# A change to a kernel

A Trainium2 kernel in raw Bass. Each change is traced through the code before it is run; then its result is given, and at the end why.

## The inputs

From the reference program:

~~~python
kernel_name = 'mk_gnn_preln_d4_gnn_r32_c6fd5d'
~~~

The reference program's inputs, by name, type and shape:

~~~text
x: float32 [3125, 64]
src: int32 [103125]
dst: int32 [103125]
edge_attr_64: float32 [103125, 64]
edge_attr_64_n2: float32 [103125, 64]
edge_type_8: int32 [103125]
edge_weight: float32 [103125]
L0_gnn_W_self: float32 [2, 64, 64]
L0_gnn_W_neigh: float32 [2, 64, 64]
L0_gnn_b_neigh: float32 [2, 64]
L1_gnn_a_mu0: float32 [64]
L1_gnn_a_ls0: float32 [64]
L1_gnn_a_mu1: float32 [64]
L1_gnn_a_ls1: float32 [64]
L1_gnn_W0: float32 [64, 64]
L1_gnn_b0: float32 [64]
L1_gnn_W1: float32 [64, 64]
L1_gnn_b1: float32 [64]
L2_gnn_W1l: float32 [64, 320]
L2_gnn_b1l: float32 [320]
L2_gnn_W1r: float32 [64, 320]
L2_gnn_b1r: float32 [320]
L2_gnn_att1: float32 [5, 64]
L2_gnn_bias1: float32 [64]
L2_gnn_W2l: float32 [64, 320]
L2_gnn_b2l: float32 [320]
L2_gnn_W2r: float32 [64, 320]
L2_gnn_b2r: float32 [320]
L2_gnn_att2: float32 [5, 64]
L2_gnn_bias2: float32 [64]
L2_gnn_Wfc: float32 [64, 64]
L2_gnn_bfc: float32 [64]
L3_gnn_W1: float32 [8, 64, 64]
L3_gnn_Q1: float32 [8, 64, 4]
L3_gnn_K1: float32 [8, 64, 4]
L3_gnn_b1: float32 [64]
L3_gnn_W2: float32 [8, 64, 64]
L3_gnn_Q2: float32 [8, 64, 4]
L3_gnn_K2: float32 [8, 64, 4]
L3_gnn_b2: float32 [64]
~~~

## The kernel

This version passes the check below. Parts that the changes do not touch are left out, as marked.

~~~python
import concourse.bass as bass
from concourse import mybir
from concourse.alu_op_type import AluOpType as ALU
from contextlib import ExitStack
F32 = mybir.dt.float32
BF16 = mybir.dt.bfloat16
I32 = mybir.dt.int32
ACT = mybir.ActivationFunctionType
AX = mybir.AxisListType.X
P = 128
N = 3125
E = 103125
D = 64
# ... lines 14 to 16 left out
NCH = 832
NT = 7
NS = NT * P
EP = 125
HALF = 8
U = 2 * HALF
TURNS = NCH // U
NG = NS // HALF
MROWS = E // C + 2
BANK = 512
R = 8
HA = 5
HR = 4
# ... lines 30 to 33 left out
FAR = -1e30
SRC, SRC_TYPE, BLOCK, DLOC, WEIGHT, SRC_LO, SRC_HI, TYPE = range(8)
assert NCH * C >= E + NB * C and NCH % U == 0 and NS >= NCH
def build(nc, io, out):
    ctx = ExitStack()
    with ctx:
        phase = [0]
        def sb(name, shape, dt=F32, stack=ctx):
            return stack.enter_context(nc.sbuf_tensor(f"{name}_{phase[0]}", shape, dt))
# ... lines 43 to 55 left out
        X = sb("X", [BN, NB, D])
# ... lines 57 to 103 left out
        with st:
# ... lines 105 to 122 left out
            be = sb("be", [P, 2, NT], F32, st)
# ... lines 124 to 146 left out
            with nc.Block() as block:
# ... lines 148 to 214 left out
                def _(pe):
# ... lines 216 to 219 left out
                    for k in range(2):
                        last = nc.tensor.transpose(ps_row[0:NT, k * P:(k + 1) * P], be[:, k, :], ident[:, :])
                    last.then_inc(s_rowsT, 1)
                    pe.wait_ge(s_slotA, 1)
                    for a in range(NREC):
                        if a >= 2:
                            pe.wait_ge(s_slotC, a - 1)
                        for t in range(NT):
                            last = nc.tensor.transpose(ps_turn[:, a % 2, t * P:(t + 1) * P], fin[:, a, t, :], ident[:, :])
                        last.then_inc(s_slotT, 1)
                @block.scalar
                def _(act):
                    act.wait_ge(s_rowsT, 1)
                    nc.scalar.activation(rows7[:, :, :], ps_row[0:NT, 0:2 * P].rearrange("t (k c) -> t k c", k=2),
                                         ACT.Copy).then_inc(s_rowsC, 1)
                    for a in range(NREC):
                        act.wait_ge(s_slotT, a + 1)
                        dest = rec[:, :, a, :] if a in (SRC, SRC_TYPE, BLOCK) else rec[:, :, a, :].bitcast(F32)
                        nc.scalar.activation(dest, ps_turn[:, a % 2, 0:NS].rearrange("p (g e) -> p g e", e=HALF), ACT.Copy).then_inc(s_slotC, 1)
                    act.wait_ge(s_x, 16 * 39)
                    for k in (1, 3):
                        last = nc.scalar.activation(e_ls[:, k, :], e_ls[:, k, :], ACT.Exp)
                    last.then_inc(s_slotC, 1)
# ... lines 243 to 352 left out
                    def _(act):
                        norm(act, None, "scalar", tiles)
                    @block.vector
                    def _(dve):
                        norm(None, dve, "vector", tiles)
            n_norm[0] += 1
        class Counted:
            def __init__(self, name, credit=0):
                self.sem, self.base, self.credit = sem(name), 0, credit
            def at(self, n):
                return self.base + self.credit + n
            def over(self, n):
                self.base += self.credit + n
# ... lines 366 to 368 left out
        loaded = [Counted(f"loaded_{h}") for h in range(2)]
        attr_loaded = [Counted(f"attr_loaded_{j}") for j in range(U)]
        msg_made = Counted("messages_made")
        onehot_made = Counted("onehots_made")
        chunk_done = Counted("chunks_done", U)
# ... lines 374 to 403 left out
        def make_onehots(dve, stage_f, S, h):
            return nc.vector.tensor_tensor(
                S[:, HALF * h:HALF * (h + 1), :], pos[:, 0:BN].unsqueeze(1).to_broadcast([P, HALF, BN]),
                stage_f[:, h, DLOC, :].unsqueeze(2).to_broadcast([P, HALF, BN]), ALU.is_equal)
# ... lines 408 to 410 left out
        def sum_chunk(ps_sum, S, j, M, width, block):
            return nc.tensor.matmul(ps_sum[0:BN, bass.ds(block * P, width)], S[:, j, :], M,
                                    start=False, stop=True, skip_group_check=True)
# ... lines 414 to 422 left out
        def dense(cat, k, pieces, take, before=None, after=None, sp_program=None, between=None, pool_program=None):
            phase[0] += 1
            es = ExitStack()
            with es:
# ... lines 427 to 429 left out
                with nc.Block() as block:
                    @block.vector
                    def _(dve):
                        if before is not None:
                            before(dve)
                        dve.sem_inc(dense_ready.sem, 1)
                        for b in range(NB):
                            dve.wait_ge(multiplied_b.sem, multiplied_b.at(b + 1))
                            take(dve, b, ps_o[0:BN, b % 2, :, :]).then_inc(taken_b.sem, 1)
                            if between is not None:
                                between(dve, b)
                        if after is not None:
                            dve.wait_ge(taken_b.sem, taken_b.at(NB))
                            after(dve)
                    @block.tensor
                    def _(pe):
# ... lines 446 to 451 left out
                        for b in range(NB):
# ... lines 453 to 457 left out
                            for n, w in enumerate(pieces):
                                last = nc.tensor.matmul(ps_o[0:BN, b % 2, n, 0:w.shape[1]], catT[0:k, b % 2, 0:BN], w,
# ... lines 460 to 462 left out
                    def _(act):
                        for b in range(NB):
                            act.wait_ge(turned_b.sem, turned_b.at(b + 1))
                            if b >= 2:
                                act.wait_ge(multiplied_b.sem, multiplied_b.at(b - 1))
                            nc.scalar.activation(catT[0:k, b % 2, 0:BN], ps_t[0:k, b % 2, 0:BN], ACT.Copy).then_inc(copied_b.sem, 1)
                    if sp_program is not None:
                        @block.sync
                        def _(sp):
                            sp_program(sp)
                    if pool_program is not None:
                        @block.gpsimd
                        def _(pool):
                            pool_program(pool)
# ... lines 477 to 488 left out
                def _(sp):
                    sp.dma_start(node_table.rearrange("(b p) f -> p b f", p=BN), tile).then_inc(written, 16)
                    sp.wait_ge(written, 16)
        def weighted_sums(SUM, hist):
            phase[0] += 1
            es = ExitStack()
            with es:
                stage = sb("stage", [P, 2, R, HALF], I32, es)
                stage_f = stage[:, :, :, :].bitcast(F32)
                G = sb("gathered_rows", [P, U, D], F32, es)
                M = sb("messages", [P, U, D + 1], F32, es)
                S = sb("onehots", [P, U, BN], F32, es)
# ... lines 501 to 504 left out
                ps_sum = pb("ps_sum", [P, 7 * BANK], F32, es)
# ... lines 506 to 508 left out
                with nc.Block() as block:
                    @block.sync
                    def _(sp):
                        with sp.Fori(0, TURNS) as i:
                            for h in range(2):
                                stage_half(sp, stage, i, h)
                        if hist:
                            sp.wait_ge(hist_made, 1)
                            sp.dma_start(hist_dram.rearrange("(h l) -> l h", l=P), HIST[:, :],
                                         allow_slow_non_contiguous=True).then_inc(hist_stored, 16)
                            sp.wait_ge(hist_stored, 16)
                            sp.dma_start(deg_out[:, :], hist_dram[0:N].rearrange("(b p) -> p b", p=BN),
                                         allow_slow_non_contiguous=True).then_inc(hist_loaded, 16)
                            sp.wait_ge(hist_loaded, 16)
                    @block.gpsimd
                    def _(pool):
                        gather_loop(pool, stage, G, D, node_table, SRC)
                    @block.scalar
                    def _(act):
                        with act.Fori(0, TURNS) as i:
                            for h in range(2):
                                act.wait_ge(staged[h].sem, staged[h].at(16 * i + 16))
                                for j in range(HALF * h, HALF * (h + 1)):
                                    act.wait_ge(gathered[j].sem, gathered[j].at(16 * i + 16))
                                    nc.scalar.activation(M[:, j, 0:D], G[:, j, :], ACT.Copy,
                                                         scale=stage_f[:, h, WEIGHT, j % HALF:j % HALF + 1]).then_inc(msg_made.sem, 1)
                    @block.vector
                    def _(dve):
                        v = nc.vector
                        v.memset(zero[:, :], 0.0)
                        v.memset(M[:, :, D:D + 1], 1.0).then_inc(ready, 1)
                        with dve.Fori(0, TURNS) as i:
                            for h in range(2):
                                dve.wait_ge(staged[h].sem, staged[h].at(16 * i + 16))
                                if hist:
                                    for tile, field, w in ((Lo, SRC_LO, P), (Hi, SRC_HI, NB)):
# ... lines 545 to 551 stand in the diff
                        link(v.tensor_copy(SUM[:, :, :], sums(ps_sum, D + 1)))
                        if hist:
                            link(v.tensor_copy(deg_in[:, :], SUM[:, :, D]))
                    @block.tensor
                    def _(pe):
                        nc.tensor.nop().then_inc(chunk_done.sem, U)
                        pe.wait_ge(ready, 1)
                        zero_sums(ps_sum, zero, 7)
                        zero_sums(ps_hist, zero, 1)
                        with pe.Fori(0, TURNS) as i:
                            for j in range(U):
# ... lines 563 to 568 left out
                                if j % HALF == 0:
                                    pe.wait_ge(onehot_made.sem, onehot_made.at(2 * i + h + 1))
# ... lines 571 to 573 left out
                                pe.wait_ge(msg_made.sem, msg_made.at(i * U + j + 1))
                                sum_chunk(ps_sum, S, j, M[:, j, :], D + 1, at[j % 4]).then_inc(chunk_done.sem, 1)
                        nc.tensor.matmul(ps_hist[:, 0:1], zero[:, 0:P], zero[:, 0:1], start=False, stop=True,
                                         skip_group_check=True).then_inc(finished, 1)
                for c in (*staged, *gathered):
                    c.over(16 * TURNS)
                msg_made.over(NCH)
                onehot_made.over(2 * TURNS)
                chunk_done.over(NCH)
        def attribute_sums(SUM, attr):
            phase[0] += 1
            es = ExitStack()
            with es:
                stage = sb("stage", [P, 2, R, HALF], I32, es)
                stage_f = stage[:, :, :, :].bitcast(F32)
                G = sb("gathered_rows", [P, U, 2 * D], F32, es)
                A = sb("attributes", [P, U, D], F32, es)
                S = sb("onehots", [P, U, BN], F32, es)
                zero = sb("zero_bank", [P, BANK], F32, es)
                ps_sum = pb("ps_sum", [P, 7 * BANK], F32, es)
                ready, finished = (once(x) for x in ("set_up", "loop_over"))
                with nc.Block() as block:
                    @block.sync
                    def _(sp):
                        with sp.Fori(0, TURNS) as i:
                            for h in range(2):
                                stage_half(sp, stage, i, h)
                                for q in range(0, HALF, 4):
                                    first = nc.values_load_multi_w_load_instructions(
                                        rows[0:1, 1, bass.ds(i * U + HALF * h + q, 4)], engines=[mybir.EngineType.SP],
                                        min_val=0, max_val=E - 1, skip_runtime_bounds_check_because="clipped to E - 1")[1]
                                    for k in range(4):
                                        j = HALF * h + q + k
                                        sp.dma_start(A[:, j, :], attr[bass.ds(first[k], C), :]).then_inc(attr_loaded[j].sem, 16)
                    @block.gpsimd
                    def _(pool):
                        gather_loop(pool, stage, G, D, node_table, SRC)
                    @block.vector
                    def _(dve):
                        v = nc.vector
                        v.memset(zero[:, :], 0.0).then_inc(ready, 1)
# ... lines 615 to 621 stand in the diff
                                    v.tensor_tensor(G[:, j, D:2 * D], G[:, j, 0:D], A[:, j, :], ALU.mult).then_inc(msg_made.sem, 1)
                        dve.wait_ge(finished, 1)
                        link(v.tensor_copy(SUM[:, :, :], sums(ps_sum, 2 * D)))
                    @block.tensor
                    def _(pe):
                        nc.tensor.nop().then_inc(chunk_done.sem, U)
                        pe.wait_ge(ready, 1)
                        zero_sums(ps_sum, zero, 7)
                        with pe.Fori(0, TURNS) as i:
                            for j in range(U):
# ... lines 632 to 637 left out
                                if j % HALF == 0:
                                    pe.wait_ge(onehot_made.sem, onehot_made.at(2 * i + h + 1))
                                pe.wait_ge(msg_made.sem, msg_made.at(i * U + j + 1))
                                sum_chunk(ps_sum, S, j, G[:, j, :], 2 * D, at[j % 4]).then_inc(chunk_done.sem, 1)
                        nc.tensor.matmul(ps_sum[:, 6 * BANK + 3 * P:7 * BANK], zero[:, 0:P], zero[:, 0:P], start=False, stop=True,
                                         skip_group_check=True).then_inc(finished, 1)
                for c in (*staged, *gathered, *attr_loaded):
                    c.over(16 * TURNS)
                msg_made.over(NCH)
                onehot_made.over(2 * TURNS)
                chunk_done.over(NCH)
# ... lines 649 to 690 left out
                def _(dve):
                    v = nc.vector
                    link(v.tensor_scalar(norm_of[:, 0, :], deg_out[:, :], 1.0, None, ALU.max))
                    v.tensor_scalar(norm_of[:, 1, :], deg_in[:, :], 1.0, None, ALU.max).then_inc(roots, 1)
                    dve.wait_ge(roots, 2)
                    link(v.reciprocal(norm_of[:, :, :], norm_of[:, :, :]))
                    for k, deg in enumerate((deg_out, deg_in)):
                        link(v.tensor_scalar(has[:, :], deg[:, :], 0.0, None, ALU.is_gt))
                        link(v.tensor_tensor(norm_of[:, k, :], norm_of[:, k, :], has[:, :], ALU.mult))
                    link(v.tensor_tensor(H[:, :, :], H[:, :, :], bcd(norm_of[:, 0, :]), ALU.mult))
                @block.scalar
                def _(act):
                    act.wait_ge(roots, 1)
                    nc.scalar.activation(norm_of[:, :, :], norm_of[:, :, :], ACT.Sqrt).then_inc(roots, 1)
# ... lines 705 to 728 left out
                def _(act):
                    nc.scalar.activation(H[:, :, :], H[:, :, :], ACT.Exp).then_inc(exps, 1)
                @block.vector
                def _(dve):
                    v = nc.vector
                    dve.wait_ge(exps, 1)
                    link(v.tensor_reduce(red[:, :], H[:, :, :], AX, ALU.add))
                    link(v.reciprocal(red[:, :], red[:, :]))
                    link(v.tensor_tensor(H[:, :, :], H[:, :, :], bcd(red[:, :]), ALU.mult))
                    link(v.tensor_tensor(X[:, :, :], X[:, :, :], H[:, :, :], ALU.add))
        masks_dram = nc.dram_tensor("masks", [P, 4 * NS], F32, kind="Internal").ap()
        row_masks_dram = nc.dram_tensor("row_masks", [HA, 6 * NS], F32, kind="Internal").ap()
        PEN_L, PEN_R, CONT, LAST = range(4)
        ROW_L, ROW_R, ROW_C, LINK_L, LINK_R, LINK_C = range(6)
        def segments_phase():
            phase[0] += 1
            es = ExitStack()
            with es:
# ... lines 747 to 757 left out
                with nc.Block() as block:
# ... lines 759 to 790 left out
                    def _(pe):
                        pe.wait_ge(ends_made, 1)
                        for k in range(2):
                            for t in range(NT):
                                last = nc.tensor.transpose(ps_r[0:HA, k, t * P:(t + 1) * P], ends[:, k, t, :], ident[:, :])
                        last.then_inc(ends_turned, 1)
                        for l in range(2):
                            for k in range(2):
                                for r in range(R):
                                    n = ((l * 2 + k) * R + r) * HR
                                    last = nc.tensor.matmul(ps_w[0:D, n:n + HR], w3t[:, l, r, :], kq[:, l, r, k, :], start=True, stop=True)
                        last.then_inc(products, 1)
                        pe.wait_ge(links_made, 1)
                        for t in range(NT):
                            last = nc.tensor.transpose(ps_c[:, t * HA:(t + 1) * HA], link_n[:, t * P:(t + 1) * P], ident[0:HA, 0:HA])
                        last.then_inc(links_turned, 1)
                    @block.sync
                    def _(sp):
                        sp.wait_ge(masks_made, 1)
                        sp.dma_start(masks_dram, masks[:, :, :, :].rearrange("p m t c -> p (m t c)")).then_inc(masks_stored, 16)
                        sp.dma_start(row_masks_dram, row_m[:, :, :].rearrange("p m c -> p (m c)")).then_inc(masks_stored, 16)
                        sp.wait_ge(masks_stored, 32)
# ... lines 813 to 824 left out
        def softmax_phase(SCORE, heads, leaky, with_self):
            phase[0] += 1
            es = ExitStack()
            with es:
# ... lines 829 to 843 left out
                with nc.Block() as block:
                    @block.sync
                    def _(sp):
                        sp.dma_start(masks[:, :, :].rearrange("p m c -> p (m c)"), masks_dram).then_inc(sm_masks_in.sem, 16)
                        sp.dma_start(row_m[:, :, :].rearrange("p m c -> p (m c)"), row_masks_dram).then_inc(sm_masks_in.sem, 16)
                        sp.wait_ge(sm_masks_in.sem, sm_masks_in.at(32))
                    @block.tensor
                    def _(pe):
                        for n in range(len(fields)):
                            if n >= 2:
                                pe.wait_ge(sm_copied_in.sem, sm_copied_in.at(n - 1))
                            for t in range(NT):
                                last = nc.tensor.transpose(ps_t[:, n % 2, t * P:(t + 1) * P], SCORE[:, t * P:(t + 1) * P, n], ident[:, :])
                            last.then_inc(sm_turned_in.sem, 1)
                        for n, (tile, at) in enumerate(rounds):
                            pe.wait_ge(sm_ends_made.sem, sm_ends_made.at(n + 1))
                            for t in range(NT):
                                last = nc.tensor.transpose(ps_r[0:heads, t * P:(t + 1) * P], by_chunk(tile)[:, :, t, at], ident[:, :])
                            last.then_inc(sm_ends_turned.sem, 1)
                            pe.wait_ge(sm_carry_made.sem, sm_carry_made.at(n + 1))
                            for t in range(NT):
                                last = nc.tensor.transpose(ps_c[:, t * heads:(t + 1) * heads], carry[:, t * P:(t + 1) * P],
# ... lines 866 to 868 left out
                        for n, (tile, h) in enumerate(fields):
                            if n >= 2:
                                pe.wait_ge(sm_copied_out.sem, sm_copied_out.at(n - 1))
                            for t in range(NT):
                                last = nc.tensor.transpose(ps_t[:, n % 2, t * P:(t + 1) * P], tile[:, h, t * P:(t + 1) * P], ident[:, :])
                            last.then_inc(sm_turned_out.sem, 1)
                    @block.scalar
                    def _(act):
                        for n, (tile, h) in enumerate(fields):
                            act.wait_ge(sm_turned_in.sem, sm_turned_in.at(n + 1))
                            nc.scalar.activation(tile[:, h, :], ps_t[:, n % 2, 0:NS], ACT.Copy).then_inc(sm_copied_in.sem, 1)
                        for n, tile in enumerate((A, AS) if with_self else (A,)):
                            act.wait_ge(sm_exp_asked.sem, sm_exp_asked.at(n + 1))
                            nc.scalar.activation(tile[:, :, :], tile[:, :, :], ACT.Exp).then_inc(sm_exp_made.sem, 1)
                        for n in range(len(fields)):
                            act.wait_ge(sm_turned_out.sem, sm_turned_out.at(n + 1))
                            nc.scalar.activation(SCORE[:, :, n], ps_t[:, n % 2, 0:NS], ACT.Copy).then_inc(sm_copied_out.sem, 1)
                    @block.vector
                    def _(dve):
# ... lines 888 to 890 left out
                        def from_left(out_t, in_t, mask, op0, op1, start):
                            for h in range(heads):
                                last = v.tensor_tensor_scan(out_t[:, h, :], masks[:, mask, :], in_t[:, h, :], start, op0, op1)
                            link(last)
                        def from_right(out_t, in_t):
                            for h in range(heads):
                                last = v.tensor_tensor_scan(out_t[:, h, back], masks[:, PEN_R, back], in_t[:, h, back], FAR, ALU.add, ALU.max)
# ... lines 898 to 930 left out
                        if with_self:
                            link(v.tensor_tensor(B[:, :, :], B[:, :, :], AS[:, :, :], ALU.max))
                        v.tensor_tensor(A[:, :, :], A[:, :, :], B[:, :, :], ALU.subtract).then_inc(sm_exp_asked.sem, 1)
                        if with_self:
# ... lines 935 to 942 left out
                        if with_self:
# ... lines 944 to 948 left out
                        if with_self:
                            link(v.tensor_tensor(AS[:, :, :], AS[:, :, :], B[:, :, :], ALU.mult))
                            link(v.tensor_tensor(AS[:, :, :], AS[:, :, :], masks[:, LAST, :].unsqueeze(1).to_broadcast([P, heads, NS]), ALU.mult))
                        dve.sem_inc(sm_out_made.sem, 1)
                sm_masks_in.over(32)
                sm_out_made.over(1)
                for c in (sm_turned_in, sm_copied_in, sm_turned_out, sm_copied_out):
                    c.over(len(fields))
                for c in (sm_exp_asked, sm_exp_made):
                    c.over(2 if with_self else 1)
# ... lines 959 to 964 stand in the diff
            for k in banks:
                for q in range(4):
                    last = nc.tensor.transpose(ps_T[0:BN, k, q, :], S[:, HALF * h + 4 * k + q, :], ident_b[:, :])
                last.then_inc(turned.sem, 1)
        def copy_turned(act, ST, ps_T, i, h, k):
            act.wait_ge(turned.sem, turned.at(4 * i + 2 * h + k + 1))
            nc.scalar.activation(ST[0:BN, HALF * h + 4 * k:HALF * h + 4 * k + 4, :], ps_T[0:BN, k, 0:4, :], ACT.Copy).then_inc(turned_copied.sem, 1)
        def stash_half(act, G, width, stash, i, h):
            for j in range(HALF * h, HALF * (h + 1)):
                act.wait_ge(gathered[j].sem, gathered[j].at(16 * i + 16))
            act.dma_start(stash[bass.ds(2 * i + h, 1), :, :].rearrange("o p r -> (o p) r"),
                          G[:, HALF * h:HALF * (h + 1), 0:width].rearrange("p c f -> p (c f)")).then_inc(stashed[h].sem, 16)
        def pair_scores(SCORE, XR, l):
            phase[0] += 1
            FA = HA * D
            GW = FA + HA
            PW = FA + 2 * HA
            es = ExitStack()
            with es:
                stage = sb("stage", [P, 2, R, HALF], I32, es)
                stage_f = stage[:, :, :, :].bitcast(F32)
                G = sb("gathered_rows", [P, U, GW], F32, es)
                S = sb("onehots", [P, U, BN], BF16, es)
                ST = sb("onehots_turned", [P, U, P], BF16, es)
                Z = sb("z", [P, 4, 2, FA], F32, es)
                RED = sb("scores_half", [P, U, 3, HA], F32, es)
                ps_T = pb("ps_T", [P, 2, 8, P], BF16, es)
                ps_Z = pb("ps_Z", [P, 2, 2, BANK], F32, es)
                with nc.Block() as block:
                    @block.sync
                    def _(sp):
                        def stage_next(i, h):
                            sp.dma_start(stage[:, h, :, :].rearrange("p a e -> p (a e)"),
                                         slots[bass.ds(2 * i + h, 1), :, :].rearrange("o p r -> (o p) r")).then_inc(staged[h].sem, 16)
                        stage_next(0, 0)
                        stage_next(0, 1)
                        with sp.Fori(0, TURNS) as i:
                            for h in range(2):
# ... lines 1003 to 1005 left out
                                sp.dma_start(stash_a[bass.ds(2 * i + h, 1), :, :].rearrange("o p r -> (o p) r"),
                                             G[:, HALF * h:HALF * (h + 1), :].rearrange("p c f -> p (c f)")).then_inc(stashed[h].sem, 16)
                                sp.wait_ge(chunk_done.sem, chunk_done.at(i * U + HALF * (h + 1)))
# ... lines 1009 to 1014 left out
                    def _(pool):
                        with pool.Fori(0, TURNS) as i:
                            for h in range(2):
                                pool.wait_ge(staged[h].sem, staged[h].at(16 * i + 16))
                                pool.sem_inc(pool_seen, 1)
                                pool.wait_ge(stashed[h].sem, stashed[h].at(16 * i))
                                pool.sem_inc(pool_seen, 1)
                                for j in range(HALF * h, HALF * (h + 1)):
                                    pool.indirect_dma_start(G[:, j, :], None, xl_table,
                                                            bass.IndirectOffsetOnAxis(stage[:, h, SRC, j % HALF:j % HALF + 1], 0)
                                                            ).then_inc(gathered[j].sem, 16)
                    @block.tensor
                    def _(pe):
                        for c, n in ((chunk_done, U), (z_made, 2), (self_kept, 2), (reduced, 4), (scored, 4), (stashed[0], 16), (stashed[1], 16)):
                            nc.tensor.nop().then_inc(c.sem, n)
                        def turn_next(i, h, k):
                            if k == 0:
                                pe.wait_ge(onehot_made.sem, onehot_made.at(2 * i + h + 1))
                            turn_onehots(pe, S, ps_T, h, (k,))
                        def turn(i, last_turn):
                            for h in range(2):
                                pe.wait_ge(staged[h].sem, staged[h].at(16 * i + 16))
                                pe.sem_inc(pe_seen, 1)
                                for q in range(HALF):
# ... lines 1039 to 1047 left out
                                    for k in range(3):
                                        last = nc.tensor.matmul(ps_Z[:, (j // 2) % 2, j % 2, 0:PW], ST[0:BN, j, :],
                                                                XR[:, k, bass.ds(at[q % 4] * PW, PW)], start=k == 0, stop=k == 2)
                                    if q % 2:
                                        last.then_inc(dest_made.sem, 1)
# ... lines 1053 to 1056 left out
                        with pe.Fori(0, TURNS - 1) as i:
# ... lines 1058 to 1060 left out
                    def _(act):
                        def keep_self(i, p):
# ... lines 1063 to 1066 left out
                            nc.scalar.activation(RED[:, 2 * p:2 * p + 2, 1:3, :], ps_Z[:, p % 2, :, FA:PW].rearrange("p c (k h) -> p c k h", h=HA),
                                                 ACT.Copy).then_inc(self_kept.sem, 1)
                        def turn(i, last_turn):
                            for p in range(8):
# ... lines 1071 to 1073 left out
                                nc.scalar.activation(Z[:, p % 4, :, :], Z[:, p % 4, :, :], ACT.Relu, scale=1.0 - SLOPE).then_inc(leaky_made.sem, 1)
# ... lines 1075 to 1077 left out
                        copy_turned(act, ST, ps_T, 0, 0, 1)
                        keep_self(0, 0)
                        with act.Fori(0, TURNS - 1) as i:
                            turn(i, False)
                        turn(TURNS - 1, True)
                    @block.vector
                    def _(dve):
# ... lines 1085 to 1091 stand in the diff
                            for k in (j, j + 1):
                                dve.wait_ge(gathered[k].sem, gathered[k].at(16 * i + 16))
                            dve.wait_ge(reduced.sem, reduced.at(8 * i + p - 3))
                            dve.wait_ge(self_kept.sem, self_kept.at(8 * i + p + 1))
                            v.tensor_tensor(Z[:, p % 4, :, :], G[:, j:j + 2, 0:FA], ps_Z[:, p % 2, :, 0:FA], ALU.add).then_inc(z_made.sem, 1)
                        def source_part(i, p):
                            i, h = i + p // 8, p % 8 // 4
                            half = slice(HALF * h, HALF * (h + 1))
                            dve.wait_ge(z_made.sem, z_made.at(8 * i + 4 * h + 4))
                            v.tensor_tensor(RED[:, half, 1, :], RED[:, half, 1, :], G[:, half, FA:GW], ALU.add).then_inc(chunk_done.sem, HALF)
                        def weigh(i, p):
                            i, p = i + p // 8, p % 8
                            dve.wait_ge(leaky_made.sem, leaky_made.at(8 * i + p + 1))
                            v.tensor_tensor(Z[:, p % 4, :, :], Z[:, p % 4, :, :],
                                            att_bc[:, l, :].unsqueeze(1).to_broadcast([P, 2, FA]), ALU.mult).then_inc(mult_made.sem, 1)
                        def reduce(i, p):
                            dve.wait_ge(scored.sem, scored.at(2 * (2 * i + p // 4 - 1)))
                            dve.wait_ge(mult_made.sem, mult_made.at(8 * i + p + 1))
                            v.tensor_reduce(RED[:, 2 * p:2 * p + 2, 0, :], Z[:, p % 4, :, :].rearrange("p c (h f) -> p c h f", f=D), AX, ALU.add).then_inc(reduced.sem, 1)
                        def score(i, h):
                            half = slice(HALF * h, HALF * (h + 1))
                            chunks = bass.ds(i * U + HALF * h, HALF)
                            dve.wait_ge(reduced.sem, reduced.at(8 * i + 4 * h + 4))
                            dve.wait_ge(chunk_done.sem, chunk_done.at(U * i + HALF * (h + 1)))
                            v.tensor_tensor(SCORE[:, chunks, 0:HA], RED[:, half, 0, :], RED[:, half, 1, :], ALU.add).then_inc(scored.sem, 1)
                            v.tensor_scalar(SCORE[:, chunks, HA:2 * HA], RED[:, half, 2, :], 1.0, None, ALU.mult).then_inc(scored.sem, 1)
# ... lines 1118 to 1130 left out
                        link(v.memset(SCORE[:, NCH:NS, :], 0.0))
# ... lines 1132 to 1147 left out
        def relation_scores(SCORE, XQ):
            phase[0] += 1
            FR = D + HR
            es = ExitStack()
            with es:
                stage = sb("stage", [P, 2, R, HALF], I32, es)
                stage_f = stage[:, :, :, :].bitcast(F32)
                G = sb("gathered_rows", [P, U, FR], F32, es)
                S = sb("onehots", [P, U, BN], BF16, es)
                ST = sb("onehots_turned", [P, U, P], BF16, es)
# ... lines 1158 to 1162 left out
                with nc.Block() as block:
                    @block.sync
                    def _(sp):
                        with sp.Fori(0, TURNS) as i:
                            for h in range(2):
                                stage_half(sp, stage, i, h, (stashed[h],))
                        for c in stashed:
                            sp.wait_ge(c.sem, c.at(16 * TURNS))
                    @block.gpsimd
                    def _(pool):
                        gather_loop(pool, stage, G, FR, rel_table, SRC_TYPE)
                    @block.tensor
                    def _(pe):
                        for c, n in ((chunk_done, U), (reduced, 4), (stashed[0], 16), (stashed[1], 16)):
                            nc.tensor.nop().then_inc(c.sem, n)
                        with pe.Fori(0, TURNS) as i:
                            for h in range(2):
                                pe.wait_ge(staged[h].sem, staged[h].at(16 * i + 16))
                                pe.sem_inc(pe_seen, 1)
                                pe.wait_ge(onehot_made.sem, onehot_made.at(2 * i + h + 1))
                                turn_onehots(pe, S, ps_T, h)
                                for q in range(HALF):
# ... lines 1185 to 1189 left out
                                    for k in range(3):
                                        last = nc.tensor.matmul(ps_Q[:, h, q * R * HR:(q + 1) * R * HR], ST[0:BN, j, :],
                                                                XQ[:, k, bass.ds(at[q % 4] * (R * HR), R * HR)], start=k == 0, stop=k == 2)
                                last.then_inc(dest_made.sem, 1)
                    @block.scalar
                    def _(act):
                        with act.Fori(0, TURNS) as i:
                            for h in range(2):
                                copy_turned(act, ST, ps_T, i, h, 0)
                                copy_turned(act, ST, ps_T, i, h, 1)
                                stash_half(act, G, FR, stash_r, i, h)
                    @block.vector
                    def _(dve):
                        v = nc.vector
                        link(v.memset(SCORE[:, NCH:NS, :], 0.0))
# ... lines 1205 to 1211 stand in the diff
                                dve.wait_ge(dest_made.sem, dest_made.at(2 * i + h + 1))
                                v.tensor_tensor(PQ[:, h, :, :, :], ps_Q[:, h, 0:HALF * R * HR].rearrange("p (c r h) -> p c r h", r=R, h=HR),
                                                T1[:, h, :, :].unsqueeze(3).to_broadcast([P, HALF, R, HR]), ALU.mult).then_inc(mult_made.sem, 1)
                                dve.wait_ge(mult_made.sem, mult_made.at(2 * i + h + 1))
                                v.tensor_reduce(RED[:, h, :, :], PQ[:, h, :, :, :].rearrange("p c r h -> p c h r"), AX, ALU.add).then_inc(reduced.sem, 1)
                                for j in range(HALF * h, HALF * (h + 1)):
                                    dve.wait_ge(gathered[j].sem, gathered[j].at(16 * i + 16))
                                dve.wait_ge(reduced.sem, reduced.at(2 * i + h + 1))
                                v.tensor_tensor(SCORE[:, bass.ds(i * U + HALF * h, HALF), :], RED[:, h, :, :],
                                                G[:, HALF * h:HALF * (h + 1), D:FR], ALU.add).then_inc(chunk_done.sem, HALF)
                for c in (*staged, *gathered, *stashed):
                    c.over(16 * TURNS)
                for c, n in ((onehot_made, 2 * TURNS), (chunk_done, NCH), (turned, 4 * TURNS), (turned_copied, 4 * TURNS), (dest_made, 2 * TURNS),
                             (leaky_made, 2 * TURNS), (mult_made, 2 * TURNS), (reduced, 2 * TURNS)):
                    c.over(n)
        def shared_sums(SUM, SCORE, heads, width, stash, with_self):
            phase[0] += 1
            out_w = D + (heads if with_self else 0)
            es = ExitStack()
            with es:
                stage = sb("stage", [P, 2, R, HALF], I32, es)
                stage_f = stage[:, :, :, :].bitcast(F32)
                G = sb("kept_rows", [P, U, width], F32, es)
# ... lines 1235 to 1240 stand in the diff
                with nc.Block() as block:
                    @block.sync
                    def _(sp):
                        with sp.Fori(0, TURNS) as i:
                            for h in range(2):
                                stage_half(sp, stage, i, h)
                                sp.dma_start(G[:, HALF * h:HALF * (h + 1), :].rearrange("p c f -> p (c f)"),
                                             stash[bass.ds(2 * i + h, 1), :, :].rearrange("o p r -> (o p) r")).then_inc(loaded[h].sem, 16)
                    @block.vector
                    def _(dve):
                        v = nc.vector
# ... lines 1252 to 1277 stand in the diff
                            for h in range(2):
                                pe.wait_ge(staged[h].sem, staged[h].at(16 * i + 16))
                                pe.sem_inc(pe_seen, 1)
                                for q in range(HALF):
                                    j = HALF * h + q
                                    if q % 4 == 0:
                                        at = load_blocks(stage[:, h], q)
# ... lines 1285 to 1291 stand in the diff
                    c.over(16 * TURNS)
# ... lines 1293 to 1299 stand in the diff
            FA = HA * D
            GW = FA + HA
            PW = FA + 2 * HA
            ls = ExitStack()
            with ls:
                phase[0] += 1
                SCORE = sb("score", [P, NS, 2 * HA], F32, ls)
                xs = ExitStack()
                with xs:
# ... lines 1309 to 1311 left out
                    with xt:
# ... lines 1313 to 1321 left out
                        def before(dve):
                            v = nc.vector
                            for k in range(2):
                                for wide, given, n in ((WA, w2, D), (BA, bc_big, BN)):
                                    link(v.tensor_copy(wide[:, k, 0:FA], given[:, 2 * l + k, :]))
                                    link(v.tensor_tensor(TMP[0:n, 0, :], wide[:, k, 0:FA], att_bc[0:n, l, :], ALU.mult))
                                    link(v.tensor_reduce(wide[:, k, FA:GW], TMP[0:n, 0, :].rearrange("p (h f) -> p h f", f=D), AX, ALU.add))
# ... lines 1329 to 1392 left out
                        def _(sp):
                            sp.dma_start(XL[:, :, :], xl_table.rearrange("(b p) f -> p b f", p=BN)).then_inc(xl_back, 16)
# ... lines 1395 to 1416 left out
        for l in range(2):
            FR = D + HR
            ls = ExitStack()
            with ls:
                phase[0] += 1
                SCORE = sb("score", [P, NS, HR], F32, ls)
# ... lines 1423 to 1457 left out
                    def _(dve):
                        v = nc.vector
                        link(v.tensor_tensor(H[:, :, :], SUM[:, :, :], bcn(bc_n[:, 7 + l, :]), ALU.add))
                        if l == 0:
                            link(v.tensor_scalar(H[:, :, :], H[:, :, :], 0.0, None, ALU.max))
                        else:
                            link(v.tensor_tensor(X[:, :, :], X[:, :, :], H[:, :, :], ALU.add))
# ... lines 1465 to 1467 left out
            def _(sp):
                sp.dma_start(out.rearrange("(b p) f -> p b f", p=BN), X[:, :, :]).then_inc(s_out, 16)
                sp.wait_ge(s_out, 16)
# ... lines 1471 to 1494 left out
~~~

## The check

Each version is built for the chip and then run in the instruction-level simulator with its race detector on. The run must end, and the outputs must be finite and agree with the reference within bounds. A version can fail by a data race, a semaphore race, a deadlock, NaN or inf, wrong values, a read of memory that it has not written, or a refusal by the build. The simulator fills memory that was never written with NaN and refuses most reads of bytes that still belong to an earlier tile. The race detector takes semaphore waits and drains, with what follows from them, as order. Queue order serves between TensorE's matmuls and transposes, except in the row-tile case below; on another engine it does not order a compute instruction's write after an earlier compute instruction's read, whatever the distance. It also counts as data races, when nothing orders them, two engines on one PSUM bank and 32-partition quadrant, reads included; two matmuls from different row tiles of one tiling mode into one bank and quadrant; and two Pool instructions in which different Q7 cores both read or both write the same 16 partitions, the cores being counted from each operand's start partition. A wait on an engine's compute instruction covers its earlier compute instructions. Most reads of SBUF or PSUM bytes last written under another tensor's name are refused, padding included.

## Change 1, to the kernel above

~~~diff
--- before.py
+++ after.py
@@ -545,7 +545,7 @@
                                         v.tensor_tensor(tile[:, HALF * h:HALF * (h + 1), :],
                                                         pos[:, 0:w].unsqueeze(1).to_broadcast([P, HALF, w]),
                                                         stage_f[:, h, field, :].unsqueeze(2).to_broadcast([P, HALF, w]), ALU.is_equal)
-                                make_onehots(dve, stage_f, S, h).then_inc(onehot_made.sem, 1)
+                                make_onehots(nc.vector, stage_f, S, h).then_inc(onehot_made.sem, 1)
                         dve.wait_ge(finished, 1)
                         if hist:
                             v.tensor_copy(HIST[:, :], ps_hist[:, 0:NB]).then_inc(hist_made, 1)
@@ -615,7 +615,7 @@
                         with dve.Fori(0, TURNS) as i:
                             for h in range(2):
                                 dve.wait_ge(staged[h].sem, staged[h].at(16 * i + 16))
-                                make_onehots(dve, stage_f, S, h).then_inc(onehot_made.sem, 1)
+                                make_onehots(nc.vector, stage_f, S, h).then_inc(onehot_made.sem, 1)
                                 for j in range(HALF * h, HALF * (h + 1)):
                                     dve.wait_ge(gathered[j].sem, gathered[j].at(16 * i + 16))
                                     dve.wait_ge(attr_loaded[j].sem, attr_loaded[j].at(16 * i + 16))
@@ -959,6 +959,10 @@
                 for c in (sm_ends_made, sm_ends_turned, sm_carry_made, sm_carry_turned):
                     c.over(len(rounds))
         mult_made = Counted("products_made")
+        act_multiplied = Counted("products_of_scalar", 2 * HALF)
+        folded = Counted("heads_folded")
+        own_copied = Counted("own_shares_copied")
+        shares_kept = Counted("shares_kept")
         reduced = Counted("scores_reduced", 4)
         scored = Counted("scores_kept", 4)
         def turn_onehots(pe, S, ps_T, h, banks=(0, 1)):
@@ -1085,7 +1089,7 @@
                         v = nc.vector
                         def onehots(i, h):
                             dve.wait_ge(staged[h].sem, staged[h].at(16 * i + 16))
-                            make_onehots(dve, stage_f, S, h).then_inc(onehot_made.sem, 1)
+                            make_onehots(nc.vector, stage_f, S, h).then_inc(onehot_made.sem, 1)
                         def add(i, p):
                             i, p = i + p // 8, p % 8
                             j = 2 * p
@@ -1205,7 +1209,7 @@
                         with dve.Fori(0, TURNS) as i:
                             for h in range(2):
                                 dve.wait_ge(staged[h].sem, staged[h].at(16 * i + 16))
-                                make_onehots(dve, stage_f, S, h).then_inc(onehot_made.sem, 1)
+                                make_onehots(nc.vector, stage_f, S, h).then_inc(onehot_made.sem, 1)
                                 v.tensor_tensor(T1[:, h, :, :], pos[:, 0:R].unsqueeze(1).to_broadcast([P, HALF, R]),
                                                 stage_f[:, h, TYPE, :].unsqueeze(2).to_broadcast([P, HALF, R]), ALU.is_equal).then_inc(leaky_made.sem, 1)
                                 dve.wait_ge(leaky_made.sem, leaky_made.at(2 * i + h + 1))
@@ -1235,6 +1239,8 @@
                 S = sb("onehots", [P, U, BN], F32, es)
                 M = sb("messages", [P, U, out_w], F32, es)
                 PR = sb("products", [P, 2, HALF, heads, D], F32, es) if with_self else None
+                SH = sb("shares_half", [P, 2, HALF, 2 * heads], F32, es) if with_self else None
+                DH = heads - 2
                 zero = sb("zero_bank", [P, BANK], F32, es)
                 ps_sum = pb("ps_sum", [P, 7 * BANK], F32, es)
                 ready, finished = (once(x) for x in ("set_up", "loop_over"))
@@ -1252,26 +1258,51 @@
                         v.memset(zero[:, :], 0.0).then_inc(ready, 1)
                         with dve.Fori(0, TURNS) as i:
                             for h in range(2):
+                                n = 2 * i + h + 1
                                 half = slice(HALF * h, HALF * (h + 1))
                                 share = SCORE[:, bass.ds(i * U + HALF * h, HALF), :]
                                 dve.wait_ge(staged[h].sem, staged[h].at(16 * i + 16))
-                                make_onehots(dve, stage_f, S, h).then_inc(onehot_made.sem, 1)
+                                make_onehots(nc.vector, stage_f, S, h).then_inc(onehot_made.sem, 1)
                                 dve.wait_ge(loaded[h].sem, loaded[h].at(16 * i + 16))
                                 if with_self:
-                                    v.tensor_tensor(PR[:, h, :, :, :], G[:, half, 0:heads * D].rearrange("p c (h f) -> p c h f", f=D),
-                                                    share[:, :, 0:heads].unsqueeze(3).to_broadcast([P, HALF, heads, D]), ALU.mult).then_inc(mult_made.sem, 1)
-                                    v.tensor_scalar(M[:, half, D:out_w], share[:, :, heads:2 * heads], 1.0, None, ALU.mult)
-                                    dve.wait_ge(mult_made.sem, mult_made.at(2 * i + h + 1))
-                                    v.tensor_reduce(M[:, half, 0:D], PR[:, h, :, :, :].rearrange("p c h f -> p c f h"), AX, ALU.add).then_inc(msg_made.sem, 1)
+                                    dve.wait_ge(chunk_done.sem, chunk_done.at((i - 1) * U + HALF * (h + 1)))
+                                    v.tensor_scalar(M[:, half, D:out_w], share[:, :, heads:2 * heads], 1.0, None, ALU.mult).then_inc(own_copied.sem, 1)
+                                    v.tensor_tensor(PR[:, h, :, 0:DH, :], G[:, half, 0:DH * D].rearrange("p c (h f) -> p c h f", f=D),
+                                                    share[:, :, 0:DH].unsqueeze(3).to_broadcast([P, HALF, DH, D]), ALU.mult).then_inc(mult_made.sem, 1)
+                                    dve.wait_ge(mult_made.sem, mult_made.at(n))
+                                    dve.wait_ge(act_multiplied.sem, act_multiplied.at(2 * HALF * n))
+                                    v.tensor_tensor(PR[:, h, :, 0:2, :], PR[:, h, :, 0:2, :], PR[:, h, :, 2:4, :], ALU.add).then_inc(folded.sem, 1)
                                 else:
                                     v.tensor_tensor(M[:, half, :].rearrange("p c (h f) -> p c h f", h=heads),
                                                     G[:, half, 0:D].rearrange("p c (h f) -> p c h f", h=heads),
                                                     share.unsqueeze(3).to_broadcast([P, HALF, heads, D // heads]), ALU.mult).then_inc(msg_made.sem, 1)
                         dve.wait_ge(finished, 1)
                         link(v.tensor_copy(SUM[:, :, :], sums(ps_sum, out_w)))
+                    if with_self:
+                        @block.gpsimd
+                        def _(pool):
+                            with pool.Fori(0, TURNS) as i:
+                                for h in range(2):
+                                    pool.wait_ge(folded.sem, folded.at(2 * i + h + 1))
+                                    nc.gpsimd.tensor_tensor(M[:, HALF * h:HALF * (h + 1), 0:D], PR[:, h, :, 0, :], PR[:, h, :, 1, :], ALU.add).then_inc(msg_made.sem, 1)
+                        @block.scalar
+                        def _(act):
+                            with act.Fori(0, TURNS) as i:
+                                for h in range(2):
+                                    act.wait_ge(chunk_done.sem, chunk_done.at((i - 1) * U + HALF * (h + 1)))
+                                    act.wait_ge(act_multiplied.sem, act_multiplied.at(2 * HALF * (2 * i + h - 1)))
+                                    nc.scalar.activation(SH[:, h, :, :], SCORE[:, bass.ds(i * U + HALF * h, HALF), :], ACT.Copy).then_inc(shares_kept.sem, 1)
+                                    act.wait_ge(shares_kept.sem, shares_kept.at(2 * i + h + 1))
+                                    act.wait_ge(loaded[h].sem, loaded[h].at(16 * i + 16))
+                                    for q in range(HALF):
+                                        for k in range(DH, heads):
+                                            nc.scalar.activation(PR[:, h, q, k, :], G[:, HALF * h + q, k * D:(k + 1) * D], ACT.Copy,
+                                                                 scale=SH[:, h, q, k:k + 1]).then_inc(act_multiplied.sem, 1)
                     @block.tensor
                     def _(pe):
                         nc.tensor.nop().then_inc(chunk_done.sem, U)
+                        if with_self:
+                            nc.tensor.nop().then_inc(act_multiplied.sem, 2 * HALF)
                         pe.wait_ge(ready, 1)
                         zero_sums(ps_sum, zero, 7)
                         with pe.Fori(0, TURNS) as i:
@@ -1285,7 +1316,12 @@
                                     if q == 0:
                                         pe.wait_ge(onehot_made.sem, onehot_made.at(2 * i + h + 1))
                                         pe.wait_ge(msg_made.sem, msg_made.at(2 * i + h + 1))
-                                    sum_chunk(ps_sum, S, j, M[:, j, :], out_w, at[q % 4]).then_inc(chunk_done.sem, 1)
+                                        if with_self:
+                                            pe.wait_ge(own_copied.sem, own_copied.at(2 * i + h + 1))
+                                    last = sum_chunk(ps_sum, S, j, M[:, j, :], out_w, at[q % 4])
+                                    if with_self:
+                                        last = sum_chunk(ps_sum, S, j, PR[:, h, q, heads - 1, :], D, at[q % 4])
+                                    last.then_inc(chunk_done.sem, 1)
                         nc.tensor.matmul(ps_sum[:, 6 * BANK + 3 * P:7 * BANK], zero[:, 0:P], zero[:, 0:P], start=False, stop=True,
                                          skip_group_check=True).then_inc(finished, 1)
                 for c in (*staged, *loaded):
@@ -1293,7 +1329,9 @@
                 for c, n in ((onehot_made, 2 * TURNS), (msg_made, 2 * TURNS), (chunk_done, NCH)):
                     c.over(n)
                 if with_self:
-                    mult_made.over(2 * TURNS)
+                    for c in (mult_made, folded, own_copied, shares_kept):
+                        c.over(2 * TURNS)
+                    act_multiplied.over(2 * NCH)
         segments_phase()
         norm_phase()
         for l in range(2):
~~~

### Trace

1. Hunks in order.
 - Weighted, attribute, pair and relation phases: the first argument of `make_onehots` becomes `nc.vector`.
 - New counters: `act_multiplied` (credit 16), `folded`, `own_copied`, `shares_kept`.
 - `shared_sums`: adds the tile `SH` [P,2,8,2*heads] and `DH = heads - 2`.
 - DVE: waits on `chunk_done`, copies own shares, multiplies heads 0..DH-1, then folds `PR` heads 2:4 onto 0:2.
 - Pool: new program adding `PR` 0 and 1 into `M`, incrementing `msg_made`.
 - ACT: new program copying shares to `SH`, then multiplying heads 3 and 4.
 - PE: a nop giving 16 to `act_multiplied`, a wait on `own_copied`, and a second `sum_chunk` on `PR` head 4.
 - Totals: `over` calls for the new counters.

2. `make_onehots`: its body calls `nc.vector.tensor_tensor` and never uses the first argument. Those hunks change nothing emitted.

3. Arithmetic. With `with_self`, `heads` is 5: `out_w` 69, `DH` 3. DVE forms products 0..2 from `G[:, half, 0:192]`; ACT forms 3 and 4 from columns 192:256 and 256:320. The fold gives 0+2 and 1+3, Pool adds the two, and PE adds `M` (69 wide) and head 4 (64 wide) at the same `at[q % 4]`. All five heads are counted once, and columns 64..68 carry the own shares. Both matmuls use `start=False` on banks cleared by `zero_sums`. Values agree.

4. Operand rules. Pool reads and writes SBUF only, fp32, from partition 0, so each core keeps its 16 partitions. ACT's scale `SH[:, h, q, k:k+1]` is a [P,1] operand. `SH` costs 2*8*10*4 = 640 bytes per partition. For relations `SH` is None and none of the new instructions is built.

5. Counts. `act_multiplied`: 16 per half, 104 halves, 1664 = `2 * NCH`, plus credit 16 in `over`. `folded`, `own_copied`, `shares_kept` and `mult_made`: one per half, 104. `msg_made`: one per half, now from Pool. All match the `over` calls.

6. Can `M` or `PR` be overwritten while still read? For turn i, DVE waits `chunk_done.at((i - 1) * U + HALF * (h + 1))`. At i=0, h=0 this is base+8, met by the nop of 16; at i=1, h=0 it is base+24, the first eight chunks. Each chunk increments on `last`, the head-4 matmul, which covers the `M` matmul before it. PE's `msg_made` wait follows Pool's read of `PR` 0 and 1, which follows `folded`, which follows the fold's read of 2 and 3. DVE's next writes, and Pool's next write of `M` (behind `folded`), are therefore ordered. ACT carries the same `chunk_done` wait, so its rewrite of heads 3 and 4 follows DVE's and PE's reads.

7. Is head 4 complete when PE reads it? PE waits `msg_made`, Pool waits `folded`, and DVE first waits `act_multiplied.at(2 * HALF * n)`. For n=1 that is base+32: the nop's 16 and the sixteen products of half 0. ACT is strict FIFO, so those are the first sixteen. The `own_copied` wait on PE covers columns 64..68 of `M`, which Pool's `msg_made` alone would reach only through `folded`.

8. Is `SH` rewritten safely? The copy is read behind `shares_kept.at(2 * i + h + 1)`. Its slot was last read two halves earlier; for i=1, h=0 ACT waits `act_multiplied` at base+32, and `chunk_done` at base+24 already implies half 0 was multiplied. The data is ordered.

9. `G` reload: the wait inside `stage_half` is left out. A `chunk_done` wait there would follow ACT's and DVE's reads by the chain of step 6; ACT's own wait on `loaded[h]` would lie in the same chain.

10. Who can meet the first waits on `act_multiplied`? There are two incrementers: PE's nop (+16) and ACT's activations (+1 each). ACT's first trip waits at `2 * HALF * (0 + 0 - 1)`, i.e. base+16-16 = base, met already. That wait proves nothing about the nop.

11. Does another wait put the nop before ACT's products? ACT waits `chunk_done` at base+8, met by `nc.tensor.nop().then_inc(chunk_done.sem, U)`. The `act_multiplied` nop comes after that one on PE, and a wait on an instruction does not cover a later one. `loaded[0]` comes from SP, whose printed lines have no link to the second nop. So ACT's sixteen increments of half 0 and the nop are unordered.

12. Next wait, i=0, h=1: base+16+16*(0+1-1) = base+16. The nop alone meets it. With the nop late, ACT's own sixteen increments of half 0 also meet it. Two different sets of increments can satisfy one wait. DVE's n=1 wait at base+32 is ambiguous likewise: nop plus half 0, or halves 0 and 1 of ACT, since ACT may pass h=1 without the nop (its `chunk_done` threshold there is base+16, the first nop again).

13. Do the other credits show the same shape? In `pair_scores` DVE's `add` waits `reduced.at(8 * i + p - 3)`, base+1 at the start, which demands the nop before any reduce. In `relation_scores`, `reduced` is incremented after `dest_made`, a later PE matmul. In `shared_sums`, `chunk_done` has PE on both sides. In those cases the credit precedes the other increments; for `act_multiplied` no such line is printed. From i=1 the `chunk_done` wait at base+24 does put the nop first, so the ambiguity is confined to turn 0, of each layer.

14. Deadlock? ACT needs `loaded` and earlier chunks, DVE needs ACT, Pool needs DVE, PE needs Pool; none needs a later trip. The loop runs.

15. Weighing. Values, data order and shapes hold; the riskiest data access, PE's read of `PR` head 4, closes on DVE's `act_multiplied` wait. The remaining fault is the turn-0 wait at base+16, which either the unordered PE nop or ACT's own sixteen increments can meet. Its data effect is harmless, but it fits the description of a semaphore race, which the detector is expected to report. A pass remains possible if the detector judges only the observed early nop.

Verdict before the run: it fails with a semaphore race (chance of passing: 42 in 100).

### Result

The version failed with a semaphore race.

~~~text
SemaphoreRace: Activation (I-13826) waits for semaphore $210 products_of_scalar >= 16, which can be met by PE (I-6769) (incremented it to 16) and also by Activation (I-6711) (incremented it to 17), Activation (I-6712) (incremented it to 18), Activation (I-6713) (incremented it to 19), Activation (I-6714) (incremented it to 20), Activation (I-6715) (incremented it to 21), Activation (I-6716) (incremented it to 22), Activation (I-6717) (incremented it to 23), Activation (I-6718) (incremented it to 24), Activation (I-6719) (incremented it to 25), Activation (I-6720) (incremented it to 26), Activation (I-6721) (incremented it to 27), Activation (I-6722) (incremented it to 28), Activation (I-6723) (incremented it to 29), Activation (I-6724) (incremented it to 30), Activation (I-6725) (incremented it to 31), Activation (I-6726) (incremented it to 32): on hardware the wait may pass after either
~~~

## Trying a fix

Steps 11 and 12 found it: $210 is `act_multiplied`, the wait for 16 is turn 0, h=1, and PE's nop (to 16) competes with Activation's sixteen products (17 to 32). Issuing that nop before the `chunk_done` nop lets Activation's existing `chunk_done` wait cover it.

~~~diff
--- before.py
+++ after.py
@@ -1301,7 +1301,7 @@
                     @block.tensor
                     def _(pe):
-                        nc.tensor.nop().then_inc(chunk_done.sem, U)
                         if with_self:
                             nc.tensor.nop().then_inc(act_multiplied.sem, 2 * HALF)
+                        nc.tensor.nop().then_inc(chunk_done.sem, U)
                         pe.wait_ge(ready, 1)
                         zero_sums(ps_sum, zero, 7)
~~~

Activation's first `chunk_done` wait, at base+8, needs the `chunk_done` nop and so covers the credit now before it. All products of Activation then follow the credit, which also settles DVE's wait at base+32 in both layers. Counts, thresholds and space are unchanged, and nothing new can block. The remaining risk is a second fault hidden behind this message, perhaps in the left-out `stage_half`; the reuse of `PR`, `M` and `SH` appears ordered. Chance of passing: 88 in 100.

The patched version passed the check.

The run confirms the swap: with the credit ahead of the `chunk_done` nop, no race is reported and no second fault showed, though the patched version was not run on a chip. The patch cures the fault and gives up nothing: every count, threshold and part of the change stays.

## Why change 1 failed

The message applies this rule: an increment that a wait did not count, and that could meet it in the place of those it counted, has to be ordered after the wait or after the increments that the wait counted. ACT's sixteen products of half 0 were ordered after neither: ACT issues them before the wait, and nothing put them after the nop. Before the change, `act_multiplied` did not exist and ACT had no program in `shared_sums`, so no such wait stood there.

By the code's arithmetic a chip's data would survive the failing version: at turn 0, h=1 no earlier use of that `SH` half exists, and DVE's wait at base+32 needs half 0 complete whether or not the nop has arrived (not run on a chip).

The trace in hindsight. The trace's verdict was right, and steps 10 to 12 decided it. Step 15's doubt, whether only the observed early nop counts, is settled: the nop did come first in the run, and the checker still objected. The ambiguity that step 12 sees in DVE's wait at base+32 is not named by the message; in the patched version the credit comes before every product, so it is gone there too. Step 7 took that wait to be met only by the nop and half 0; step 12 shows the other way, and step 7's conclusion about the data holds in both. Step 3 on `zero_sums` and step 9 on `stage_half` leaned on left-out lines; the patched version's pass is consistent with both.

To carry over. When a credit is given by a nop on one engine to a counter that another engine increments, check at the first trips whether the second engine's increments can reach a threshold in the credit's place. If they can, order them after the credit or after the wait that counts it. A wait on a nop's increment covers the nops that its engine issued before it, with what follows from that, but not what the engine issues later, so the order of two nops can decide.
